# A change to a kernel

A Trainium2 kernel in raw Bass. Each change is traced through the code before it is run; then its result is given, and at the end why.

## The inputs

From the reference program:

~~~python
kernel_name = 'mk_xattn_ffn_d1_seqx_r4_6bf2ae'
~~~

The reference program's inputs, by name, type and shape:

~~~text
x: float32 [32, 256, 256]
fside_BxSxS_0: float32 [32, 256, 256]
ctx_1024: float32 [32, 256, 256]
mask_Bx16xSxS_bk1: bool [32, 16, 256, 256]
L0_xattn_Wq: float32 [1024, 256]
L0_xattn_bq: float32 [1024]
L0_xattn_Wk: float32 [1024, 256]
L0_xattn_bk: float32 [1024]
L0_xattn_Wgk: float32 [1024, 256]
L0_xattn_bgk: float32 [1024]
L0_xattn_Wv: float32 [1024, 256]
L0_xattn_bv: float32 [1024]
L0_xattn_Wgv: float32 [1024, 256]
L0_xattn_bgv: float32 [1024]
L0_xattn_Wo: float32 [256, 1024]
L0_xattn_bo: float32 [256]
L0_ffn_kernel: bfloat16 [256, 256]
L0_ffn_input_scale: float32 [1]
L0_ffn_kernel_scale: float32 [1]
L0_ffn_bias: bfloat16 [256]
~~~

## The kernel

This version passes the check below. Parts that the changes do not touch are left out, as marked.

~~~python
from contextlib import ExitStack
import concourse.bass as bass
from concourse import mybir
F32 = mybir.dt.float32
F32R = mybir.dt.float32r
BF16 = mybir.dt.bfloat16
U8 = mybir.dt.uint8
U32 = mybir.dt.uint32
ALU = mybir.AluOpType
ACT = mybir.ActivationFunctionType
AX_X = mybir.AxisListType.X
P = 128
B, S, D, H = 32, 256, 256, 16
DK = 64
NK = 2 * S
QT = S // P
DT = D // P
KT = NK // P
GH = 4
NG = H // GH
GW = GH * DK
RING = 4
SCORE_SCALE = -1.0 / DK ** 0.5
LN_EPS = 1e-5
MASK_ROWS = 2 * GH * QT
SCORE_LIMIT = 3.0e38
MASK_STEP = 2.0 ** 80
# ... lines 28 to 30 left out
PLACES = {
    (0, "A"): ("k0", 1), (0, "B"): ("q", 1), (1, "A"): ("wo0_prev", 0), (1, "B"): ("k1", 1),
    (2, "A"): ("wo1_prev", 0), (2, "B"): ("q", 2), (3, "A"): ("v0", 1), (3, "B"): ("k0", 2), (4, "A"): ("v1", 1),
    (5, "A"): ("v0", 2), (5, "B"): ("k1", 2), (6, "A"): ("v1", 2), (6, "B"): ("q", 3), (7, "A"): ("k0", 3),
    (7, "B"): ("xq_prev", 0), (8, "A"): ("k1", 3), (9, "A"): ("v0", 3), (9, "B"): ("v1", 3),
    (10, "A"): ("zt_next", 0), (10, "B"): ("ff_prev", 0), (11, "B"): ("q", 0),
    (12, "A"): ("k0", 0), (12, "B"): ("v0", 0), (13, "B"): ("k1", 0), (15, "A"): ("v1", 0),
}
SLOT_ORDER = [(h, place) for h in range(H) for place in "AB"]
PROLOGUE = [("zt_next", 0), ("q", 0), ("k0", 0), ("k1", 0), ("v0", 0), ("v1", 0)]
WO = ("wo0_prev", "wo1_prev")
PREV = WO + ("xq_prev", "ff_prev")
def chunks_of(first, last):
    def kept(place, chunk):
        kind, group = chunk
        if first and kind in PREV:
            return False
        own = kind in PREV or group > 0
        return own or not last
    return {place: PLACES[place] for place in SLOT_ORDER if place in PLACES and kept(place, PLACES[place])}
FIRST = list(chunks_of(True, False).values())
STEADY = list(chunks_of(False, False).values())
K_KINDS = ("k0", "k1")
V_KINDS = ("v0", "v1")
SPLIT = ("zt_next", "q") + K_KINDS
ALL_KINDS = SPLIT + V_KINDS + PREV
assert (H - 1, "B") not in PLACES
MISC_BANKS = 1
def banks_of(order):
    return {key: i % MISC_BANKS for i, key in enumerate(order)}
BANK = banks_of(PLACES[place] for place in SLOT_ORDER if place in PLACES)
EARLY_BANK = banks_of(PROLOGUE)
def counted(chunks, banks, kinds, bank):
    return sum(kind in kinds and bank in (None, banks[kind, n]) for kind, n in chunks)
def count_before(b, kinds, bank=None):
    head = counted(PROLOGUE, EARLY_BANK, kinds, bank)
    if isinstance(b, int) and b == 0:
        return head
    per = counted(STEADY, BANK, kinds, bank)
    return per * b + (head + counted(FIRST, BANK, kinds, bank) - per)
def early_before(kind):
    at = PROLOGUE.index((kind, 0))
    return counted(PROLOGUE[:at], EARLY_BANK, ALL_KINDS, EARLY_BANK[kind, 0])
LAST = list(chunks_of(False, True).values())
def tail_before(kind):
    ahead = [(k, 0) for k in PREV[:PREV.index(kind)]]
    bank = BANK[kind, 0]
    return count_before(B - 1, ALL_KINDS, bank) + counted(LAST + ahead, BANK, ALL_KINDS, bank)
AFTER_K1 = counted(STEADY[STEADY.index(("k1", 0)) + 1:], BANK, ALL_KINDS, BANK["k1", 0])
V_TURN = {chunk: i % 2 for i, chunk in enumerate(chunk for chunk in STEADY if chunk[0] in V_KINDS)}
class Chunks:
    def __init__(self, b, first=False, last=False):
        self.b, self.at = b, chunks_of(first, last)
        self.order = list(self.at)
    def before(self, place, kinds, bank=None):
        ahead = [self.at[p] for p in self.order[:self.order.index(place)]]
        return count_before(self.b, kinds, bank) + counted(ahead, BANK, kinds, bank)
    def fills_before(self, place):
        return self.before(place, ALL_KINDS, BANK[self.at[place]])
    def through(self, kind, group, kinds=None):
        place = next(p for p in self.order if self.at[p] == (kind, group))
        return (self.before(place, kinds) if kinds else self.fills_before(place)) + 1
def xattn_ffn_kernel(nc, x, side_t, ctx_t, mask, wq_t, bq, wk_t, bk, wgk_t, bgk, wv_t, bv, wgv_t, bgv,
                     wo_t, bo, ffn_w, s_in, s_k, ffn_bias, out):
    with ExitStack() as ctx:
        def sb(name, shape, dt):
            return ctx.enter_context(nc.sbuf_tensor(name, shape, dt))
        def psum(name, shape, dt=F32):
            return ctx.enter_context(nc.psum_tensor(name, shape, dt))
        def sem(name):
            return ctx.enter_context(nc.semaphore(name))
# ... lines 102 to 113 left out
        side_raw = sb("side_raw", [P, DT, S], F32)
        kv_hi = sb("kv_hi", [P, DT, NK], F32R)
        kv_lo = sb("kv_lo", [P, DT, NK], F32R)
        x_sb = sb("x_sb", [P, QT, D], F32)
        xbo = sb("xbo", [P, QT, D], F32)
# ... lines 119 to 124 left out
        z2 = sb("z2", [P, QT * D], BF16)
# ... lines 126 to 132 left out
        minus_half = sb("minus_half", [P, QT], F32)
        q_hi = sb("q_hi", [P, 2, GH // 2, S], F32R)
        q_lo = sb("q_lo", [P, 2, GH // 2, S], F32R)
        k_hi = sb("k_hi", [P, 2, GH // 2, NK], F32R)
        k_lo = sb("k_lo", [P, 2, GH // 2, NK], F32R)
        v_hl = sb("v_hl", [P, 2, KT, GH, 2 * DK], F32R)
        mask_sb = sb("mask_sb", [P, MASK_ROWS + 1, S], U8)
        v_out = sb("v_out", [P, 2, 512], F32)
        probs = sb("probs", [P, RING, QT, NK], F32)
        pt_hi = sb("pt_hi", [P, 2, KT, S], F32R)
        pt_lo = sb("pt_lo", [P, 2, KT, S], F32R)
        neg_max = sb("neg_max", [P, RING, QT], F32)
        sums = sb("sums", [P, RING, QT], F32)
        recips = sb("recips", [P, RING, QT], F32)
        o_lo = sb("o_lo", [DK, S], F32)
        o_first = sb("o_first", [DK, S], F32)
        ps_scores = psum("ps_scores", [P, 2, QT, NK])
        ps_pt = psum("ps_pt", [P, 2, 2, S])
        ps_o = psum("ps_o", [P, 512])
        ps_misc = psum("ps_misc", [P, MISC_BANKS, 512])
        w_loaded = {n: sem(f"w_loaded_{n}") for n in names}
        w_split = sem("w_split")
        w_hi_done = sem("w_hi_done")
        consts_loaded = sem("consts_loaded")
        wo_loaded = sem("wo_loaded")
        ident_zero = sem("ident_zero")
        ident_done = sem("ident_done")
        consts_done = sem("consts_done")
        prep_chain = sem("prep_chain")
        mask_loaded = [sem("mask_loaded0"), sem("mask_loaded1")]
        side_loaded = sem("side_loaded")
        ctx_loaded = sem("ctx_loaded")
        x_loaded = sem("x_loaded")
        out_stored = sem("out_stored")
        scores_done = sem("scores_done")
        pt_full = sem("pt_full")
        o_full = sem("o_full")
        misc_full = [sem(f"misc_full{i}") for i in range(MISC_BANKS)]
        misc_free = [sem(f"misc_free{i}") for i in range(MISC_BANKS)]
        hi_done = sem("hi_done")
        v_hi_done = sem("v_hi_done")
# ... lines 174 to 179 left out
        o_done = sem("o_done")
        min_done = sem("min_done")
        recip_done = sem("recip_done")
        norm_done = sem("norm_done")
# ... lines 184 to 201 left out
        CONSTS = 16 * 10
        W_SCALE = {"q": SCORE_SCALE / MASK_STEP}
        QUANT_STEPS = 5
# ... lines 205 to 210 left out
        def split_parts(kind, n):
            if kind == "zt_next":
                flat = "p t s -> p (t s)"
                return [(slice(0, 512), zt_hi[:].rearrange(flat), zt_lo[:].rearrange(flat), None)]
            halves = [slice(j * S, (j + 1) * S) for j in range(2)]
            if kind == "q":
                return [(half, q_hi[:, n % 2, j, :], q_lo[:, n % 2, j, :], qk_bias[:, 0, n * 2 + j:n * 2 + j + 1])
                        for j, half in enumerate(halves)]
            i = int(kind[1])
            p = n * 2 + i
            return [(half, k_hi[:, n % 2, i, half], k_lo[:, n % 2, i, half], qk_bias[:, 1 + j, p:p + 1])
                    for j, half in enumerate(halves)]
        block = ctx.enter_context(nc.Block())
        waits_passed = {e: sem(f"waits_passed_{e}") for e in ("sp", "pool", "dve")}
        def wait_apart(engine, name, semaphore, value):
            engine.wait_ge(semaphore, value)
            engine.sem_inc(waits_passed[name], 1)
        @block.sync
        def _(sp):
            def load_mask(b, n):
                if not (isinstance(b, int) and b == 0 and n < 2):
                    wait_apart(sp, "sp", min_done, QT * (H * b + GH * (n - 1)))
                src = one(mask, b).rearrange("o p n -> (o p) n")
                rows = mask_sb[:, n % 2 * GH * QT:(n % 2 + 1) * GH * QT, :].rearrange("p r s -> p (r s)")
                sp.dma_start(rows, src[:, n * GH * QT * S:(n + 1) * GH * QT * S]).then_inc(mask_loaded[n % 2], 16)
            def one(ap, b):
                return ap[b:b + 1] if isinstance(b, int) else ap[bass.ds(b, 1)]
            def load_x(b):
                sp.dma_start(x_sb[:], one(x, b).rearrange("o (t p) d -> p (o t) d", p=P)).then_inc(x_loaded, 16)
            def load_side(b):
                sp.dma_start(side_raw[:],
                             one(side_t, b).rearrange("o (t p) k -> p (o t) k", p=P)).then_inc(side_loaded, 16)
            def load_ctx(b):
                sp.dma_start(scr_b[:].rearrange("p (t k) -> p t k", t=DT),
                             one(ctx_t, b).rearrange("o (t p) k -> p (o t) k", p=P)).then_inc(ctx_loaded, 16)
            def load_weight(n):
                before = names.index(n) - len(stages)
                if before >= 0:
                    sp.wait_ge(w_split, before + 1)
                sp.dma_start(stage[n].rearrange("p (t n) -> p t n", t=DT),
                             w_src[n].rearrange("(t p) n -> p t n", p=P)).then_inc(w_loaded[n], 16)
            def load_const(dst, src):
                sp.dma_start(dst, src).then_inc(consts_loaded, 16)
            def row(src, width):
                return src.rearrange("(o n) -> o n", o=1).broadcast_to([P, width])
            load_x(0)
# ... lines 257 to 277 left out
            def store(b):
                wait_apart(sp, "sp", out_done, b + 1)
                sp.dma_start(one(out, b).rearrange("o (t p) d -> p (o t) d", p=P), y[:]).then_inc(out_stored, 16)
            def batch(b, first=False, last=False):
                for h in range(H):
                    if h == 0:
                        if not first:
                            load_mask(b, 1)
                        if not last:
                            wait_apart(sp, "sp", kv_split, 2 * (b + 1))
                            load_side(b + 1)
                    if h == 2:
                        load_mask(b, 2)
                    if h == 6 and not last:
                        wait_apart(sp, "sp", xbo_done, b + 1)
                        load_x(b + 1)
                    if h == 6:
                        load_mask(b, 3)
                    if h == 8:
                        if not last:
                            if not first:
                                wait_apart(sp, "sp", xq_done, b)
                            load_ctx(b + 1)
                    if h == 15 and not first:
                        store(b - 1)
                    if h == 10 and not last:
                        load_mask(b + 1, 0)
# ... lines 305 to 311 left out
        def _(pool):
# ... lines 313 to 317 left out
            def rstd_of(which, mv_ready, var_ready, rstd_ready, n):
                wait_apart(pool, "pool", mv_ready, QT * n)
                nc.gpsimd.tensor_scalar(var_eps[:, which, :], mv[:, which, :, 1], 1.0, LN_EPS,
                                        ALU.mult, ALU.add).then_inc(var_ready, 1)
                pool.wait_ge(var_ready, n)
                nc.gpsimd.tensor_tensor(rstd[:, which, :], var_eps[:, which, :], minus_half[:],
                                        ALU.pow).then_inc(rstd_ready, 1)
            def split_rows(n, part):
                loaded = (side_loaded, ctx_loaded)[part]
                raw = (side_raw[:], scr_b[:].rearrange("p (t k) -> p t k", t=DT))[part]
                keys = slice(part * S, (part + 1) * S)
                wait_apart(pool, "pool", loaded, 16 * n)
                nc.gpsimd.tensor_scalar(kv_hi[:, :, keys], raw, 1.0, 0.0, ALU.mult, ALU.add).then_inc(kvhi_done, 1)
                pool.wait_ge(kvhi_done, 2 * (n - 1) + part + 1)
                nc.gpsimd.tensor_tensor(kv_lo[:, :, keys], raw, kv_hi[:, :, keys].bitcast(F32),
                                        ALU.subtract).then_inc(kv_split, 1)
            def copy_x(b):
                pool.wait_ge(z_done, QT * (b + 1))
                for t in range(QT):
                    i = nc.gpsimd.tensor_tensor(xbo[:, t, :], x_sb[:, t, :], bo_rows[:], ALU.add)
                i.then_inc(xbo_done, 1)
            def split_values(kind, n, bank, copied, before):
                src = v_out[:, V_TURN[kind, n], :].rearrange("p (k d) -> p k d", d=DK)
                half = int(kind[1])
                v = v_hl[:, n % 2, 2 * half:2 * half + 2, :, :].rearrange("p k h d -> p (k h) d")
                hi, lo = v[:, :, 0:DK], v[:, :, DK:2 * DK]
                wait_apart(pool, "pool", misc_free[bank], copied)
                nc.gpsimd.tensor_scalar(hi, src, 1.0, 0.0, ALU.mult, ALU.add).then_inc(v_hi_done, 1)
                pool.wait_ge(v_hi_done, before + 1)
                nc.gpsimd.tensor_tensor(lo, src, hi.bitcast(F32), ALU.subtract).then_inc(v_ready, 1)
            def norm(h, g):
                wait_apart(pool, "pool", recip_done, g + 1)
                for t in range(QT):
                    p = probs[:, h % RING, t, :]
                    nc.gpsimd.tensor_scalar(p, p, recips[:, h % RING, t:t + 1], 1.0,
                                            ALU.mult, ALU.mult).then_inc(norm_done, 1)
            def scale_quant_in(b):
                wait_apart(pool, "pool", z2_done, QT * (b + 1))
                nc.gpsimd.tensor_scalar(scr_a[:], z2[:], rs_in_col, 1.0, ALU.mult, ALU.mult).then_inc(v_done, 1)
            def finish(b, ff_freed):
                pool.wait_ge(misc_free[BANK["ff_prev", 0]], ff_freed)
                for t in range(QT):
                    nc.gpsimd.tensor_tensor(f1[:, t, :], f1[:, t, :], fb_rows[:], ALU.add).then_inc(f2_done, 1)
                pool.wait_ge(f2_done, QT * (b + 1))
                nc.gpsimd.tensor_tensor(y[:], y[:], f1[:], ALU.add).then_inc(out_done, 1)
# ... lines 363 to 366 left out
            for j, kind in enumerate(V_KINDS):
                split_values(kind, 0, EARLY_BANK[kind, 0], early_before(kind) + 1, j)
            def batch(b, first=False, last=False):
                c = Chunks(b, first, last)
                def split_at(place):
                    if c.at.get(place, ("",))[0] in V_KINDS:
                        split_values(*c.at[place], BANK[c.at[place]], c.fills_before(place) + 1,
                                     c.before(place, V_KINDS))
                for h in range(H):
                    split_at((h - 1, "B"))
                    if h == 11 and not last:
                        pool.wait_ge(misc_full[BANK["v1", 3]], c.through("v1", 3))
                        split_rows(b + 2, 1)
                    if not (last and h == H - 1):
                        norm(h + 1, H * b + h + 1)
                    if h == 3 and not first:
                        rstd_of(0, mv_y, var_y, rstd_y, b)
                    split_at((h, "A"))
                    if h == 5:
                        copy_x(b)
                    if h == 4 and not first:
                        scale_quant_in(b - 1)
                    if h == 8 and not last:
                        rstd_of(1, mv_x, var_x, rstd_x, b + 2)
                    if h == 14 and not first:
                        finish(b - 1, c.through("ff_prev", 0))
                    if h == 10 and not last:
                        pool.wait_ge(misc_full[BANK["v0", 3]], c.through("v0", 3))
                        split_rows(b + 2, 0)
            norm(0, 0)
            batch(0, first=True)
            with pool.Fori(1, B - 1) as b:
                batch(b)
            batch(B - 1, last=True)
            rstd_of(0, mv_y, var_y, rstd_y, B)
            scale_quant_in(B - 1)
            finish(B - 1, tail_before("ff_prev") + 1)
        @block.tensor
        def _(pe):
            mm = nc.tensor.matmul
            def split_product(dst, a_hi, a_lo, b_hi, b_lo):
                n = 0
                for t in range(DT):
                    for a, c in ((a_hi, b_hi), (a_lo, b_hi), (a_hi, b_lo)):
                        n += 1
                        last = mm(dst, a(t), c(t), start=(n == 1), stop=(n == 3 * DT))
                return last
            def chunk(c, place):
                kind, n = c.at[place]
                if kind == "q" and n == 0:
                    pe.wait_ge(misc_free[BANK["zt_next", 0]], c.through("zt_next", 0))
                if kind == "k0" and n == 0:
                    pe.wait_ge(kv_split, 2 * (c.b + 2))
                if kind == "zt_next":
                    pe.wait_ge(z_done, QT * (c.b + 2))
                if kind in WO:
                    pe.wait_ge(o_done, H * c.b)
                if kind == "xq_prev":
                    pe.wait_ge(xq_done, c.b)
                bank = BANK[kind, n]
                pe.wait_ge(misc_free[bank], c.fills_before(place))
                run_chunk(kind, n, bank).then_inc(misc_full[bank], 1)
            def run_chunk(kind, n, bank):
                halves = [ps_misc[:, bank, j * S:(j + 1) * S] for j in range(2)]
                for j, dst in enumerate(halves):
                    if kind == "zt_next":
                        for q in range(QT):
                            last = nc.tensor.transpose(dst[:, q * P:(q + 1) * P],
                                                       scr_a[:, q * D + j * P:q * D + (j + 1) * P], ident[:])
                    elif kind == "q":
                        p = n * GH // 2 + j
                        cols = slice(p * P, (p + 1) * P)
                        last = split_product(dst, lambda t: w_hi["q"][:, t, cols], lambda t: w_lo["q"][:, t, cols],
                                             lambda t: zt_hi[:, t, :], lambda t: zt_lo[:, t, :])
                    elif kind in K_KINDS:
                        p = n * GH // 2 + int(kind[1])
                        w, cols, keys = ("k", "gk")[j], slice(p * P, (p + 1) * P), slice(j * S, (j + 1) * S)
                        last = split_product(dst, lambda t: w_hi[w][:, t, cols], lambda t: w_lo[w][:, t, cols],
                                             lambda t: kv_hi[:, t, keys], lambda t: kv_lo[:, t, keys])
                    elif kind in V_KINDS:
                        w, cols = ("v", "gv")[int(kind[1])], slice(n * GW, (n + 1) * GW)
                        at = (2 * int(kind[1]) + j) * P
                        keys = slice(at, at + P)
                        last = split_product(dst, lambda t: kv_hi[:, t, keys], lambda t: kv_lo[:, t, keys],
                                             lambda t: w_hi[w][:, t, cols], lambda t: w_lo[w][:, t, cols])
                    elif kind in WO and j == 0:
                        tile = slice(WO.index(kind) * P, (WO.index(kind) + 1) * P)
                        for p in range(H // 2):
                            last = mm(dst, o_t[:, p, tile], wo_sb[:, p, :], start=(p == 0), stop=(p == H // 2 - 1))
                    elif kind == "xq_prev" and j == 0:
                        bf = dst.bitcast(BF16)
                        for t in range(DT):
                            for q in range(QT):
                                last = nc.tensor.transpose(bf[:, t * S + q * P:t * S + (q + 1) * P],
                                                           xq[:, q * D + t * P:q * D + (t + 1) * P], ident_bf[:])
                    elif kind == "ff_prev":
                        for t in range(DT):
                            last = mm(dst, xq_t[:, t, j * P:(j + 1) * P], ffn_q[:, t, :],
                                      start=(t == 0), stop=(t == DT - 1))
                return last
            def burst(pair, g):
                r, a = pair // 2 % 2, pair % 2
                if not (isinstance(g, int) and g == 0):
                    pe.wait_ge(min_done, QT * g)
                for t in range(QT):
                    unit(r, a, t, lambda e: ps_scores[:, e, t, :])
            def unit(r, a, t, dst):
                rows = slice(t * P, (t + 1) * P)
                for n, (q, k) in enumerate(((q_hi, k_hi), (q_lo, k_hi), (q_hi, k_lo))):
                    for e in range(2):
                        own = slice(e * DK, (e + 1) * DK)
                        last = mm(dst(e), q[own, r, a, rows], k[own, r, a, :], start=(n == 0), stop=(n == 2))
                last.then_inc(scores_done, 1)
            def transposes(h, g, first=False):
                pe.wait_ge(norm_done, QT * (g + 1))
                for k in range(2):
                    if not first:
                        pe.wait_ge(ptlo_done, 2 * g - 1 + k)
                    for j in range(2):
                        for t in range(QT):
                            kt = 2 * k + j
                            last = nc.tensor.transpose(ps_pt[:, k, j, t * P:(t + 1) * P],
                                                       probs[:, h % RING, t, kt * P:(kt + 1) * P], ident[:])
                    last.then_inc(pt_full, 1)
            def outputs(h, g, first=False):
                pe.wait_ge(ptlo_done, 2 * (g + 1))
                if not first:
                    pe.wait_ge(o_done, g)
                n, i = h // GH, h % GH
                for kt in range(KT):
                    for pt in (pt_hi, pt_lo):
                        last = mm(ps_o[:, 0:S], v_hl[:, n % 2, kt, i, :], pt[:, h % 2, kt, :],
                                  start=(kt == 0 and pt is pt_hi), stop=(kt == KT - 1 and pt is pt_lo))
                last.then_inc(o_full, 1)
            pe.wait_ge(ident_done, 1)
            pe.wait_ge(z_done, QT)
            for kind, n in PROLOGUE:
                if kind != "zt_next":
                    pe.wait_ge(w_split, {"q": 1, "k0": 3, "k1": 3, "v0": 4, "v1": 5}[kind])
                if kind == "q":
                    pe.wait_ge(misc_free[EARLY_BANK["zt_next", 0]], 1)
                if kind == "k0":
                    pe.wait_ge(kv_split, 2)
                bank = EARLY_BANK[kind, n]
                if early_before(kind) > 0:
                    pe.wait_ge(misc_free[bank], early_before(kind))
                run_chunk(kind, n, bank).then_inc(misc_full[bank], 1)
            for kind in ("q", "k0"):
                pe.wait_ge(misc_free[EARLY_BANK[kind, 0]], early_before(kind) + 1)
            burst(0, 0)
            def batch(b, first=False, last=False):
                c = Chunks(b, first, last)
                def do(place):
                    if place in c.at:
                        chunk(c, place)
                for h in range(H):
                    g = H * b + h
                    ahead = h + 2
                    if h % 2 == 0 and not (last and ahead >= H):
                        nxt = ahead // GH % NG
                        if ahead % GH == 0:
                            for kind in ("q", "k0"):
                                pe.wait_ge(misc_free[BANK[kind, nxt]], c.through(kind, nxt))
                        elif nxt > 0:
                            pe.wait_ge(misc_free[BANK["k1", nxt]], c.through("k1", nxt))
                        elif first:
                            pe.wait_ge(misc_free[EARLY_BANK["k1", 0]], early_before("k1") + 1)
                        else:
                            bank = BANK["k1", 0]
                            pe.wait_ge(misc_free[bank], count_before(b, ALL_KINDS, bank) - AFTER_K1)
                        burst(ahead // 2 % (H // 2), g + 2)
                    do((h, "A"))
                    transposes(h, g, first and h == 0)
                    if not (first and h == 0):
                        if h == 1:
                            pe.wait_ge(v_ready, count_before(b, V_KINDS))
                        elif (h - 1) % GH == 0:
                            pe.wait_ge(v_ready, c.through("v1", (h - 1) // GH, V_KINDS))
                        outputs((h - 1) % H, g - 1, first and h == 1)
                    do((h, "B"))
            batch(0, first=True)
            with pe.Fori(1, B - 1) as b:
                batch(b)
            batch(B - 1, last=True)
            outputs(H - 1, H * B - 1)
            for kind in PREV:
                if kind in WO:
                    pe.wait_ge(o_done, H * B)
                if kind == "xq_prev":
                    pe.wait_ge(xq_done, B)
                bank = BANK[kind, 0]
                pe.wait_ge(misc_free[bank], tail_before(kind))
                run_chunk(kind, 0, bank).then_inc(misc_full[bank], 1)
        @block.scalar
        def _(act):
            def split_his(kind, n, bank, before):
                act.wait_ge(misc_full[bank], before + 1)
                for cols, hi, _, bias in split_parts(kind, n):
                    if bias is None:
                        last = nc.scalar.copy(hi, ps_misc[:, bank, cols])
                    else:
                        last = nc.scalar.activation(hi, ps_misc[:, bank, cols], ACT.Identity, bias=bias)
                last.then_inc(hi_done, 1)
            def chunk(kind, n, bank, before):
                if kind in SPLIT:
                    split_his(kind, n, bank, before)
                elif kind == "xq_prev":
                    act.wait_ge(misc_full[bank], before + 1)
                    nc.scalar.copy(xq_t[:].rearrange("p t s -> p (t s)"),
                                   ps_misc[:, bank, 0:S].bitcast(BF16)).then_inc(misc_free[bank], 1)
                elif kind == "ff_prev":
                    act.wait_ge(misc_full[bank], before + 1)
                    nc.scalar.activation(f1[:].rearrange("p t d -> p (t d)"), ps_misc[:, bank, :], ACT.Copy,
                                         scale=ss_col).then_inc(misc_free[bank], 1)
            def exps(h, g):
                for t in range(QT):
                    act.wait_ge(min_done, QT * g + t + 1)
                    p = probs[:, h % RING, t, :]
                    nc.scalar.activation(p, p, ACT.Exp, bias=neg_max[:, h % RING, t:t + 1], scale=-1.0,
                                         accum_out=sums[:, h % RING, t:t + 1]).then_inc(exp_done, 1)
            def pt_his(h, g, free=True):
                for k in range(2):
                    act.wait_ge(pt_full, 2 * g + k + 1)
                    if free and k == 0:
                        act.wait_ge(o_full, g - 1)
                    nc.scalar.copy(pt_hi[:, h % 2, 2 * k:2 * k + 2, :], ps_pt[:, k, :, :]).then_inc(pthi_done, 1)
            def o_los(g, first=False):
                act.wait_ge(o_full, g + 1)
                if not first:
                    act.wait_ge(o_done, g)
                nc.scalar.copy(o_lo[:], ps_o[DK:P, 0:S]).then_inc(olo_done, 1)
            def weight_hi(n):
                act.wait_ge(w_loaded[n], 16)
                nc.scalar.activation(w_hi[n][:].rearrange("p t n -> p (t n)"), stage[n], ACT.Copy,
                                     scale=W_SCALE.get(n, 1.0)).then_inc(w_hi_done, 1)
            hi_after = {"q": ("v",), "k0": ("gv",)}
            weight_hi("q")
            for i, (kind, n) in enumerate(PROLOGUE):
                if i == 1:
                    weight_hi("k")
                    weight_hi("gk")
                    act.wait_ge(consts_done, 1)
                chunk(kind, n, EARLY_BANK[kind, n], early_before(kind))
                for w in hi_after.get(kind, ()):
                    weight_hi(w)
            exps(0, 0)
            def batch(b, first=False, last=False):
                c = Chunks(b, first, last)
                def do(place):
                    if place in c.at:
                        chunk(*c.at[place], BANK[c.at[place]], c.fills_before(place))
                for h in range(H):
                    g = H * b + h
                    if not (last and h == H - 1):
                        exps((h + 1) % H, g + 1)
                    do((h, "A"))
                    pt_his(h, g, free=not (first and h < 2))
                    if not (first and h == 0):
                        o_los(g - 1, first and h == 1)
                    do((h, "B"))
            batch(0, first=True)
            with act.Fori(1, B - 1) as b:
                batch(b)
            batch(B - 1, last=True)
            o_los(H * B - 1)
            for kind in PREV:
                if kind not in WO:
                    chunk(kind, 0, BANK[kind, 0], tail_before(kind))
        @block.vector
        def _(dve):
            V = nc.vector
            def e4m3fn(v, t, dst, n, halves=(0, 1)):
                base = QUANT_STEPS * n - QUANT_STEPS
                def step(i, ins):
                    ins.then_inc(quant_chain, 1)
                    dve.wait_ge(quant_chain, base + i)
# ... lines 643 to 649 left out
                step(5, V.scalar_tensor_tensor(out=t, in0=v, scalar=E4_OVERFLOW, in1=v, op0=ALU.mult, op1=ALU.mult))
                return V.scalar_tensor_tensor(out=dst, in0=t, scalar=0.0, in1=v, op0=ALU.mult, op1=ALU.add)
            def split_los(kind, n, bank, before):
                wait_apart(dve, "dve", hi_done, before + 1)
                for cols, hi, lo, bias in split_parts(kind, n):
                    src = ps_misc[:, bank, cols]
                    if bias is None:
                        last = V.tensor_tensor(lo, src, hi.bitcast(F32), ALU.subtract)
                    else:
                        last = V.scalar_tensor_tensor(out=lo, in0=src, scalar=bias, in1=hi.bitcast(F32),
                                                      op0=ALU.add, op1=ALU.subtract)
                last.then_inc(misc_free[bank], 1)
            def moments(which, src, bn_ready, mv_ready, n):
                for t in range(QT):
                    V.bn_stats(stats[:, which, t, :], src[:, t, :]).then_inc(bn_ready, 1)
                for t in range(QT):
                    wait_apart(dve, "dve", bn_ready, QT * (n - 1) + t + 1)
                    V.bn_aggr(mv[:, which, t, :], stats[:, which, t, :]).then_inc(mv_ready, 1)
            def normalise(which, dst, src, done):
                for t in range(QT):
                    V.tensor_scalar(dst[:, t * D:(t + 1) * D], src[:, t, :], mv[:, which, t, 0:1],
                                    rstd[:, which, t:t + 1], ALU.subtract, ALU.mult).then_inc(done, 1)
            def copy_values(kind, n, bank, before, v_before):
                cols = slice(n * GW, (n + 1) * GW)
                dve.wait_ge(misc_full[bank], before + 1)
                if v_before is not None:
                    dve.wait_ge(v_ready, v_before - 1)
                half = int(kind[1])
                bias = v_bias[:, half:half + 1, cols].broadcast_to([P, 2, GW])
                V.tensor_tensor(v_out[:, V_TURN[kind, n], :].rearrange("p (k c) -> p k c", c=GW),
                                ps_misc[:, bank, :].rearrange("p (k c) -> p k c", c=GW), bias,
                                ALU.add).then_inc(misc_free[bank], 1)
            def chunk(kind, n, c, place):
                bank = BANK[kind, n]
                if kind in V_KINDS:
                    copy_values(kind, n, bank, c.fills_before(place), c.before(place, V_KINDS))
                elif kind in SPLIT:
                    split_los(kind, n, bank, c.before(place, SPLIT))
                elif kind in WO:
                    attended(kind, c.fills_before(place), c.b)
            def attended(kind, before, b):
                t, bank = WO.index(kind), BANK[kind, 0]
                dve.wait_ge(misc_full[bank], before + 1)
                dve.wait_ge(xbo_done, b)
                if t == 0 and not (isinstance(b, int) and b == 1):
                    dve.wait_ge(out_stored, 16 * (b - 1))
                V.tensor_tensor(y[:, t, :], ps_misc[:, bank, 0:D], xbo[:, t, :], ALU.add).then_inc(misc_free[bank], 1)
                if t == QT - 1:
                    dve.wait_ge(misc_free[bank], before + 1)
                    moments(0, y, bn_y, mv_y, b)
            def mins(h, g, free=True):
                n, i = h // GH, h % GH
                if free:
                    wait_apart(dve, "dve", pt_full, 2 * (g - RING + 1))
                for t in range(QT):
                    row = (n % 2 * GH + i) * QT + t
                    if h % 2 == 0:
                        wait_apart(dve, "dve", scores_done, g + t + 1)
                    s = ps_scores[:, h % 2, t, :].rearrange("p (k s) -> p k s", s=S)
                    p = probs[:, h % RING, t, :].rearrange("p (k s) -> p k s", s=S)
                    V.tensor_tensor_reduce(out=p, in0=s, in1=mask_sb[:, row::MASK_ROWS - row, :], scale=MASK_STEP,
                                           scalar=SCORE_LIMIT, op0=ALU.add, op1=ALU.min,
                                           accum_out=neg_max[:, h % RING, t:t + 1]).then_inc(min_done, 1)
            def recip(h, g):
                dve.wait_ge(exp_done, QT * (g + 1))
                V.reciprocal(recips[:, h % RING, :], sums[:, h % RING, :]).then_inc(recip_done, 1)
            def pt_los(h, g):
                for k in range(2):
                    dve.wait_ge(pthi_done, 2 * g + k + 1)
                    V.tensor_tensor(pt_lo[:, h % 2, 2 * k:2 * k + 2, :], ps_pt[:, k, :, :],
                                    pt_hi[:, h % 2, 2 * k:2 * k + 2, :].bitcast(F32),
                                    ALU.subtract).then_inc(ptlo_done, 1)
            def o_adds(h, g):
                dve.wait_ge(olo_done, g + 1)
                e = h % 2
                dst = o_first[:] if h == 0 else o_t[e * DK:(e + 1) * DK, h // 2, :]
                V.tensor_tensor(dst, ps_o[0:DK, 0:S], o_lo[:], ALU.add).then_inc(o_done, 1)
            V.memset(mask_sb[:, MASK_ROWS, :], 0).then_inc(mask_zeros, 1)
            dve.wait_ge(x_loaded, 16)
# ... lines 729 to 733 left out
            def weight_lo(i):
                n = names[i]
                hi = w_hi[n][:].rearrange("p t n -> p (t n)")
                dve.wait_ge(w_hi_done, i + 1)
                V.scalar_tensor_tensor(out=w_lo[n][:].rearrange("p t n -> p (t n)"), in0=stage[n],
                                       scalar=W_SCALE.get(n, 1.0), in1=hi.bitcast(F32),
                                       op0=ALU.mult, op1=ALU.subtract).then_inc(w_split, 1)
# ... lines 741 to 744 left out
            dve.wait_ge(consts_loaded, CONSTS)
            V.tensor_scalar(qk_bias[:, 0, :], qk_bias[:, 0, :], SCORE_SCALE / MASK_STEP, None,
                            ALU.mult).then_inc(prep_chain, 1)
            V.reciprocal(scales[:, 2:4], scales[:, 0:2])
            V.tensor_tensor(ss_col, s_in_col, s_k_col, ALU.mult).then_inc(consts_done, 1)
            dve.wait_ge(prep_chain, 1)
            split_los("q", 0, EARLY_BANK["q", 0], 1)
            weight_lo(3)
            split_los("k0", 0, EARLY_BANK["k0", 0], 2)
            weight_lo(4)
            split_los("k1", 0, EARLY_BANK["k1", 0], 3)
            copy_values("v0", 0, EARLY_BANK["v0", 0], early_before("v0"), None)
            copy_values("v1", 0, EARLY_BANK["v1", 0], early_before("v1"), None)
            dve.wait_ge(mask_zeros, 1)
            dve.wait_ge(mask_loaded[0], 16)
            mins(0, 0, free=False)
            mins(1, 1, free=False)
            recip(0, 0)
            def quantise_weights(half):
                v_w, t_w = scr_a[:], y[:].rearrange("p a b -> p (a b)")
                if half == 0:
                    dve.wait_ge(consts_done, 1)
                    V.tensor_scalar(v_w, xq[:], rs_k_col, None, ALU.mult).then_inc(prep_chain, 1)
                    dve.wait_ge(prep_chain, 2)
                e4m3fn(v_w, t_w, ffn_q[:].rearrange("p t n -> p (t n)"), 1, (half,))
            def quantise(b, half):
                if half == 0:
                    dve.wait_ge(v_done, b)
                last = e4m3fn(scr_a[:], scr_b[:], xq[:], b + 1, (half,))
                if half == 1:
                    last.then_inc(xq_done, 1)
            def normalise_y(b):
                dve.wait_ge(rstd_y, b)
                normalise(0, z2, y, z2_done)
            def batch(b, first=False, last=False):
                c = Chunks(b, first, last)
                def do(place):
                    if place in c.at:
                        chunk(*c.at[place], c, place)
                for h in range(H):
                    g = H * b + h
                    if not (last and h >= H - 2):
                        ahead = h + 2
                        if ahead % GH == 0:
                            nxt = ahead // GH % NG
                            dve.wait_ge(mask_loaded[nxt % 2], 16 * (2 * (b + ahead // H) + nxt // 2 + 1))
                        mins(ahead % H, g + 2, not (first and ahead < RING))
                    if not (last and h == H - 1):
                        recip((h + 1) % H, g + 1)
                    do((h, "A"))
                    if h == 9 and not last:
                        dve.wait_ge(rstd_x, b + 2)
                        normalise(1, scr_a, x_sb, z_done)
                    if h == 3:
                        dve.wait_ge(o_done, g - 2)
                        V.tensor_copy(o_t[0:DK, 0, :], o_first[:])
                    pt_los(h, g)
                    if not (first and h == 0):
                        o_adds((h - 1) % H, g - 1)
                    do((h, "B"))
                    if h == 3 and not first:
                        normalise_y(b)
                    if h in (4, 5) and first:
                        quantise_weights(h - 4)
                    if h in (5, 6) and not first:
                        quantise(b, h - 5)
                    if h == 7 and not last:
                        dve.wait_ge(x_loaded, 16 * (b + 2))
                        moments(1, x_sb, bn_x, mv_x, b + 2)
            batch(0, first=True)
            with dve.Fori(1, B - 1) as b:
                batch(b)
            batch(B - 1, last=True)
            o_adds(H - 1, H * B - 1)
            for kind in WO:
                attended(kind, tail_before(kind), B)
            normalise_y(B)
            quantise(B, 0)
            quantise(B, 1)
def kernel(**inputs):
# ... lines 825 to 830 left out
    def columns(name):
        return w[name].reshape(-1, P).T
# ... lines 833 to 842 left out
    arrays = {f"{k}_dram": np.ascontiguousarray(v) for k, v in arrays.items()}
    nc = bacc.Bacc("TRN2", target_bir_lowering=False, num_devices=1,
                   dynamic_dma_scratch_size=1024)
    args = [nc.dram_tensor(k, v.shape, mybir.dt.from_np(v.dtype), kind="ExternalInput").ap()
            for k, v in arrays.items()]
    args.append(nc.dram_tensor("out_dram", (B, S, D), F32, kind="ExternalOutput").ap())
# ... lines 849 to 852 left out
~~~

## The check

Each version is built for the chip and then run in the instruction-level simulator with its race detector on. The run must end, and the outputs must be finite and agree with the reference within bounds. A version can fail by a data race, a semaphore race, a deadlock, NaN or inf, wrong values, a read of memory that it has not written, or a refusal by the build. The simulator fills memory that was never written with NaN and refuses most reads of bytes that still belong to an earlier tile.

## Change 1, to the kernel above

~~~diff
--- before.py
+++ after.py
@@ -55,7 +55,7 @@
 SPLIT = ("zt_next", "q") + K_KINDS
 ALL_KINDS = SPLIT + V_KINDS + PREV
 assert (H - 1, "B") not in PLACES
-MISC_BANKS = 1
+MISC_BANKS = 2
 def banks_of(order):
     return {key: i % MISC_BANKS for i, key in enumerate(order)}
 BANK = banks_of(PLACES[place] for place in SLOT_ORDER if place in PLACES)
@@ -146,7 +146,7 @@
         recips = sb("recips", [P, RING, QT], F32)
         o_lo = sb("o_lo", [DK, S], F32)
         o_first = sb("o_first", [DK, S], F32)
-        ps_scores = psum("ps_scores", [P, 2, QT, NK])
+        ps_scores = psum("ps_scores", [P, 2, NK])
         ps_pt = psum("ps_pt", [P, 2, 2, S])
         ps_o = psum("ps_o", [P, 512])
         ps_misc = psum("ps_misc", [P, MISC_BANKS, 512])
@@ -464,18 +464,15 @@
                             last = mm(dst, xq_t[:, t, j * P:(j + 1) * P], ffn_q[:, t, :],
                                       start=(t == 0), stop=(t == DT - 1))
                 return last
-            def burst(pair, g):
+            def unit(pair, t, g):
                 r, a = pair // 2 % 2, pair % 2
-                if not (isinstance(g, int) and g == 0):
-                    pe.wait_ge(min_done, QT * g)
-                for t in range(QT):
-                    unit(r, a, t, lambda e: ps_scores[:, e, t, :])
-            def unit(r, a, t, dst):
                 rows = slice(t * P, (t + 1) * P)
+                if not (isinstance(g, int) and g + t == 0):
+                    pe.wait_ge(min_done, 2 * (g + t))
                 for n, (q, k) in enumerate(((q_hi, k_hi), (q_lo, k_hi), (q_hi, k_lo))):
                     for e in range(2):
                         own = slice(e * DK, (e + 1) * DK)
-                        last = mm(dst(e), q[own, r, a, rows], k[own, r, a, :], start=(n == 0), stop=(n == 2))
+                        last = mm(ps_scores[:, e, :], q[own, r, a, rows], k[own, r, a, :], start=(n == 0), stop=(n == 2))
                 last.then_inc(scores_done, 1)
             def transposes(h, g, first=False):
                 pe.wait_ge(norm_done, QT * (g + 1))
@@ -513,7 +510,8 @@
                 run_chunk(kind, n, bank).then_inc(misc_full[bank], 1)
             for kind in ("q", "k0"):
                 pe.wait_ge(misc_free[EARLY_BANK[kind, 0]], early_before(kind) + 1)
-            burst(0, 0)
+            unit(0, 0, 0)
+            unit(0, 1, 0)
             def batch(b, first=False, last=False):
                 c = Chunks(b, first, last)
                 def do(place):
@@ -522,19 +520,19 @@
                 for h in range(H):
                     g = H * b + h
                     ahead = h + 2
-                    if h % 2 == 0 and not (last and ahead >= H):
+                    if not (last and ahead >= H):
                         nxt = ahead // GH % NG
                         if ahead % GH == 0:
                             for kind in ("q", "k0"):
                                 pe.wait_ge(misc_free[BANK[kind, nxt]], c.through(kind, nxt))
-                        elif nxt > 0:
+                        elif ahead % GH == 2 and nxt > 0:
                             pe.wait_ge(misc_free[BANK["k1", nxt]], c.through("k1", nxt))
-                        elif first:
+                        elif ahead % GH == 2 and first:
                             pe.wait_ge(misc_free[EARLY_BANK["k1", 0]], early_before("k1") + 1)
-                        else:
+                        elif ahead % GH == 2:
                             bank = BANK["k1", 0]
                             pe.wait_ge(misc_free[bank], count_before(b, ALL_KINDS, bank) - AFTER_K1)
-                        burst(ahead // 2 % (H // 2), g + 2)
+                        unit(ahead // 2 % (H // 2), h % 2, g + 2 - h % 2)
                     do((h, "A"))
                     transposes(h, g, first and h == 0)
                     if not (first and h == 0):
@@ -580,7 +578,7 @@
                                          scale=ss_col).then_inc(misc_free[bank], 1)
             def exps(h, g):
                 for t in range(QT):
-                    act.wait_ge(min_done, QT * g + t + 1)
+                    act.wait_ge(min_done, 2 * (g - h % 2 + t) + h % 2 + 1)
                     p = probs[:, h % RING, t, :]
                     nc.scalar.activation(p, p, ACT.Exp, bias=neg_max[:, h % RING, t:t + 1], scale=-1.0,
                                          accum_out=sums[:, h % RING, t:t + 1]).then_inc(exp_done, 1)
@@ -697,15 +695,14 @@
                 if t == QT - 1:
                     dve.wait_ge(misc_free[bank], before + 1)
                     moments(0, y, bn_y, mv_y, b)
-            def mins(h, g, free=True):
-                n, i = h // GH, h % GH
-                if free:
-                    wait_apart(dve, "dve", pt_full, 2 * (g - RING + 1))
-                for t in range(QT):
-                    row = (n % 2 * GH + i) * QT + t
-                    if h % 2 == 0:
-                        wait_apart(dve, "dve", scores_done, g + t + 1)
-                    s = ps_scores[:, h % 2, t, :].rearrange("p (k s) -> p k s", s=S)
+            def mins(pair, t, g, free=True):
+                if free and t == 0:
+                    wait_apart(dve, "dve", pt_full, 2 * (g + 2 - RING))
+                wait_apart(dve, "dve", scores_done, g + t + 1)
+                for e in range(2):
+                    h = 2 * pair + e
+                    row = (h // GH % 2 * GH + h % GH) * QT + t
+                    s = ps_scores[:, e, :].rearrange("p (k s) -> p k s", s=S)
                     p = probs[:, h % RING, t, :].rearrange("p (k s) -> p k s", s=S)
                     V.tensor_tensor_reduce(out=p, in0=s, in1=mask_sb[:, row::MASK_ROWS - row, :], scale=MASK_STEP,
                                            scalar=SCORE_LIMIT, op0=ALU.add, op1=ALU.min,
@@ -757,8 +754,8 @@
             copy_values("v1", 0, EARLY_BANK["v1", 0], early_before("v1"), None)
             dve.wait_ge(mask_zeros, 1)
             dve.wait_ge(mask_loaded[0], 16)
-            mins(0, 0, free=False)
-            mins(1, 1, free=False)
+            mins(0, 0, 0, free=False)
+            mins(0, 1, 0, free=False)
             recip(0, 0)
             def quantise_weights(half):
                 v_w, t_w = scr_a[:], y[:].rearrange("p a b -> p (a b)")
@@ -788,7 +785,7 @@
                         if ahead % GH == 0:
                             nxt = ahead // GH % NG
                             dve.wait_ge(mask_loaded[nxt % 2], 16 * (2 * (b + ahead // H) + nxt // 2 + 1))
-                        mins(ahead % H, g + 2, not (first and ahead < RING))
+                        mins(ahead % H // 2, h % 2, g + 2 - h % 2, not (first and ahead < RING))
                     if not (last and h == H - 1):
                         recip((h + 1) % H, g + 1)
                     do((h, "A"))
~~~

### Trace

1. Hunks in order.
   - `MISC_BANKS` goes from 1 to 2. This touches `ps_misc`, `misc_full[]`, `misc_free[]` and every count taken per bank.
   - `ps_scores` goes from [P,2,QT,NK] (4 banks) to [P,2,NK] (2 banks).
   - `burst` and the old `unit` become `unit(pair, t, g)`, which waits on `min_done` at 2*(g+t).
   - The prologue issues `unit(0,0,0)` and `unit(0,1,0)`.
   - The PE batch issues one unit per h, with its q/k waits gated by `ahead % GH`.
   - `exps` gets a new `min_done` value.
   - `mins(pair, t, g)` handles both heads of a pair for one t, with a new `pt_full` value.
   - The DVE prologue and batch calls change to match.

2. PSUM space. `ps_scores` takes 2 banks, `ps_pt` is 2*2*256*4 = 4096 B or 2 banks, `ps_o` is 1 and `ps_misc` is 2. The sum is 7 of 8. Each score matmul writes 512 fp32, exactly one bank.

3. Is a score bank rewritten before DVE has read it? Unit index u = g+t, and each unit produces two `min_done`. Unit 0 has no wait. Unit 1 waits for 2, which is both mins of unit 0. At h=0 the call is `unit(1,0,2)`, u=2, waiting for 4. At h=1 it is `unit(1,1,2)`, u=3, waiting for 6. At h=15 u = g+2 with g odd, waiting for 2(g+2). DVE waits `scores_done` >= u+1 before it reads. Both directions are closed.

4. Can the PE wait at h deadlock? It needs the mins of u=g+1, issued at the top of DVE's iteration h-1. Those need only the unit from PE's iteration h-1 and DVE work through h-2. There is no cycle.

5. `exps` for head h tile t: its min is number 2*(g - h%2 + t) + h%2 + 1. Head 0 waits for 1 and 3; head 1 (g=1) waits for 2 and 4; head 2 waits for 5 and 7. These match the emission order e=0, e=1 per unit. For an even head, t=1 is produced at DVE's preceding odd h, before `recip` of that head. This holds.

6. `probs` ring. A t=0 `mins` with even g writes heads g and g+1, replacing g-4 and g-3. The wait 2*(g+2-RING) = 2(g-2) is the `pt_full` count through head g-3. For g=4 that is 4, so heads 0 and 1 are transposed. The t=1 call follows it on DVE. At h=0 and h=1 of the first batch `free` is false, and no earlier head has used slots 2 and 3. The wait names transposes that `pt_los` of the preceding iteration already needed, so it cannot hang.

7. Mask. Rows remain (h//GH%2*GH + h%GH)*QT + t. `load_mask` waits for multiples of 8 mins, and four heads are four units or 8 mins, so group boundaries still agree. `mask_loaded` is awaited at even h, before both t calls of a pair.

8. q/k slots are now read one iteration later, at odd h. `("q",2)` at (2,B) overwrites group 0; heads 2 and 3 were scored at h=0 and 1. `("k1",2)` at (5,B) comes after h=1. `("q",3)` at (6,B) comes after h=5, the last read of group 1. `("q",0)` at (11,B) comes after h=9. ACT writes only after `misc_full` of the later chunk, and the Trainium skill's tensor page states that matmuls start and complete in program order. Read-after-write waits sit at even h and cover the odd unit that follows.

9. Bank map for two banks, by index in slot order: k0_1 0, q1 1, wo0 2, k1_1 3, wo1 4, q2 5, v0_1 6, k0_2 7, v1_1 8, v0_2 9, k1_2 10, v1_2 11, q3 12, k0_3 13, xq_prev 14, k1_3 15, v0_3 16, v1_3 17, zt_next 18, ff_prev 19, q0 20, k0_0 21, v0_0 22, k1_0 23, v1_0 24. Even indices use bank 0 and odd indices bank 1. Thus wo0, wo1 and xq_prev use bank 0, while ff_prev uses bank 1.

10. Counts. Early banks are zt 0, q 1, k0 0, k1 1, v0 0, v1 1. Early k1: `early_before` = 1, so the wait is 2, correct for q then k1. AFTER_K1 counts bank-1 fills after k1_0: only v1_0 follows, in bank 0, so 0. For b=1 bank 1 holds 3 + 11 = 14 fills, ending at k1_0. Correct.

11. Which dependencies were carried only by the single shared bank? `q0` waits explicitly for zt_next. `attended` uses wo0 and wo1, both on bank 0, with its own count. `v_out` is guarded by `v_ready`. That leaves `ff_prev`: its matmul reads `xq_t`, which ACT writes in `nc.scalar.copy(xq_t..., ps_misc[:, bank, 0:S]...)`, followed by `misc_free[bank]`. PE's `chunk` has no explicit wait for this.

12. Inside a batch, does something else close it? xq_prev fills bank 0 at (7,B). At (9,A) v0_3 on bank 0 waits `misc_free[0]` >= `fills_before`, which includes xq_prev's release. That precedes ff_prev at (10,B). Closed, and v0_3 is also kept in the last batch.

13. In the tail, `for kind in PREV` runs wo0, wo1, xq_prev, ff_prev back to back. xq_prev waits `xq_done` >= B and bank 0, then transposes and increments `misc_full[0]`. For ff_prev the only wait is `pe.wait_ge(misc_free[1], tail_before("ff_prev"))`. `tail_before` counts bank-1 fills in LAST and in the three kinds ahead; all three are bank 0 and add nothing. The last bank-1 fill in LAST is ff_prev at (10,B), released by ACT's `f1` copy in that batch. The value is therefore already met without the tail xq_prev copy.

14. So PE's `mm(dst, xq_t[:, t, ...], ffn_q...)` has no wait on ACT's tail copy into `xq_t`. With one bank, the ff_prev wait counted xq_prev's release; the split removed that edge. ACT waits only for `misc_full[0]`, so its write and PE's read are unordered. PE queue order does not order ACT.

15. Other places. f1 reuse in the tail goes through `scale_quant_in`, `quantise`, `xq_done` and PE, behind `finish(B-2)` on Pool. `split_rows` waits on v0_3 and v1_3, which in PE order follow every k chunk that reads the rows being replaced. Mixed ACT/DVE increments of `misc_free` are serialised by PE's waits before each fill. Lines 741 to 744 (the early zt split) are not printed; the finding does not need them.

16. Weighing: the score restructuring balances, and no deadlock or count error was found. One fault stands, certain in the code: the tail `ff_prev` matmul reads `xq_t` with nothing ordering it after ACT's copy. The race detector should report it at the end of the run; without it, stale values would follow. The forecast is a data race.

Verdict before the run: it fails with a data race (chance of passing: 4 in 100).

### Result

The version failed with a data race.

~~~text
RaceCondition: Single-core race (core 0)
WRITE(z2) without proper synchronization with prior op READ(z2) which is PE instruction #19837, but this WRITE is only synchronized with PE instructions through #19836.
Prior Instruction I-3161 :  PE Matmult wait:S[misc_free1]>=384 out=[dt.float32@ps_misc_set+512:[[1024, 128], [1, 256]]] in=[dt.bfloat16@ffn_q_set:[[512, 128], [1, 256]], dt.bfloat16@z2_set:[[512, 128], [1, 128]]] start_tensor_calc=True stop_tensor_calc=False tile_size=(128, 128) tile_position=(0, 0) 
Current Instruction I-4057 : ACT TensorCopy wait:S[misc_full0]>=415 out=[dt.bfloat16@z2_set:[[512, 128], [1, 512]]] in=[dt.bfloat16@ps_misc_set:[[2048, 128], [1, 512]]]  update:S[misc_free0]++1
~~~

## Trying a fix

Steps 13 and 14 found this. I-3161, waiting for `misc_free1` at 384, is the tail `ff_prev` matmul; I-4057, waiting for `misc_full0` at 415, is ACT's tail `xq_t` copy. The name `z2_set` suggests that left-out lines likely place `xq_t` in `z2`'s bytes.

~~~diff
--- before.py
+++ after.py
@@ -553,4 +553,6 @@
                 if kind == "xq_prev":
                     pe.wait_ge(xq_done, B)
+                if kind == "ff_prev":
+                    pe.wait_ge(misc_free[BANK["xq_prev", 0]], tail_before("xq_prev") + 1)
                 bank = BANK[kind, 0]
                 pe.wait_ge(misc_free[bank], tail_before(kind))
~~~

`tail_before("xq_prev")` is 414, so PE waits for 415 on `misc_free[0]`, the increment of ACT's tail copy itself. That copy needs only the earlier `xq_prev` transposes, so no cycle forms, and no later increment of that semaphore exists. In the batches `v0_3` already supplies the edge. The remaining risk is a wrong value or a race after the stopping point, in the short tail of `ff_prev` and `finish`. Chance of passing: 92 in 100.

The patched version passed the check.

The run confirms that one wait on bank 0 suffices in the simulator; the patched version was not run on a chip. It cures the race, and both banks and the score units stay. It forbids only the overlap of the tail `ff_prev` matmul with ACT's copy, which was the fault itself. "needs only the earlier `xq_prev` transposes": ACT's queue also puts `o_los(H * B - 1)` first, still without a cycle. The message bears out the shared bytes, since it names `z2_set` for both accesses that the code makes to `xq_t`; the lines that place `xq_t` there are left out.

## Why change 1 failed

The rule comes from the code and the Trainium skill's overview: engines run independently and only semaphores order them. With one bank, `ff_prev`'s wait on `misc_free[bank]` counted the release of `xq_prev` just before it, so the bank's count also carried the data dependency through `xq_t`. The message lists the matmul's read as the prior access, so ACT's copy had not yet supplied the data. A chip could multiply stale data too (not run).

The trace in hindsight. The forecast of a data race was right. Steps 13 and 14 decided it. Step 12's closure of the in-batch case recounts correctly and agrees with the run: the patched version adds no wait there and passes. Its one added tail wait removes the failure, so the score restructuring, the ring and the per-bank counts in steps 3 to 10 pass the simulator. Step 4's "need only" leaves out the `pt_full` and `mask_loaded` waits, which steps 6 and 7 take up; its conclusion that there is no cycle held. Step 15 left the unprinted early `zt_next` split open, and the finding did not rest on it.

To carry over. When one shared buffer with one release count is divided into several banks, list each data dependency between chunks that now lie in different banks and find the wait that carries it, in the drain after the loop as well as in the body.
